# A change to a kernel

A Trainium2 kernel in raw Bass. Each change is traced through the code before it is run; then its result is given, and at the end why.

## The inputs

From the reference program:

~~~python
kernel_name = 'mk_conv_seq_d4_conv_nchw384_r2_b30434'
~~~

The reference program's inputs, by name, type and shape:

~~~text
x: float32 [2, 192, 112, 112]
L0_conv_qkv_w: float32 [192, 576]
L0_conv_proj_w: float32 [192, 192]
L0_conv_proj_b: float32 [192]
L0_conv_ln1_g: float32 [192]
L0_conv_ln1_b: float32 [192]
L0_conv_ln2_g: float32 [192]
L0_conv_ln2_b: float32 [192]
L0_conv_fc1_w: float32 [192, 768]
L0_conv_fc1_b: float32 [768]
L0_conv_fc2_w: float32 [768, 192]
L0_conv_fc2_b: float32 [192]
L1_conv_fusion_w: float32 [192, 384]
L1_conv_fusion_b: float32 [192]
L1_conv_ln_w: float32 [192]
L1_conv_ln_b: float32 [192]
L2_conv_dw_w: float32 [192, 1, 7, 7]
L2_conv_dw_b: float32 [192]
L2_conv_ln_w: float32 [192]
L2_conv_ln_b: float32 [192]
L2_conv_w1: float32 [192, 768]
L2_conv_b1: float32 [768]
L2_conv_grn_gamma: float32 [768]
L2_conv_grn_beta: float32 [768]
L2_conv_w2: float32 [768, 192]
L2_conv_b2: float32 [192]
L3_conv_w_lk: float32 [192, 1, 13, 13]
L3_conv_w_b0: float32 [192, 1, 5, 5]
L3_conv_w_b1: float32 [192, 1, 7, 7]
L3_conv_w_b2: float32 [192, 1, 7, 7]
L3_conv_w_b3: float32 [192, 1, 3, 3]
L3_conv_w_b4: float32 [192, 1, 3, 3]
L3_conv_w_b5: float32 [192, 1, 3, 3]
L3_conv_bn_gamma: float32 [7, 192]
L3_conv_bn_beta: float32 [7, 192]
L3_conv_bn_mean: float32 [7, 192]
L3_conv_bn_var: float32 [7, 192]
~~~

## The kernel

This version passes the check below. Parts that the changes do not touch are left out, as marked.

~~~python
import concourse.bass as bass
from concourse import mybir
from contextlib import ExitStack
F32 = mybir.dt.float32
F32R = mybir.dt.float32r
ALU = mybir.AluOpType
ACT = mybir.ActivationFunctionType
AX = mybir.AxisListType
C = 192
KC = 2
CH = C // KC
HID = 4 * C
MC = HID // 128
IMG, BY, BX = 2, 14, 7
HW = 112
PER = BY * BX
NB = IMG * PER
NP = NB // 2
NS = IMG * BY
NH, HD = 8, 24
ROW = HW * 8
KW = 13
GP = 40
GROWS = 32
GSZ = GROWS * GP
GRUN = 24 * GP
# ... lines 27 to 30 left out
class Step:
    def __init__(self, g, j, unroll):
        self.g, self.j, self.unroll = g, j, unroll
    def ahead(self, k):
        return Step(self.g, self.j + k, self.unroll)
    def blocks(self):
        return [Step(self.g, 2 * self.j + i, 2 * self.unroll) for i in range(2)]
    def back(self, lag):
        return Step(self.g, self.j - lag, self.unroll)
    @property
    def n(self):
        return self.g * self.unroll + self.j
    def upto(self, k):
        return min(self.n + k, NB) if self.fixed else self.n + k
    @property
    def fixed(self):
        return isinstance(self.g, int)
    def reached(self, k):
        return not self.fixed or self.n >= k
    def inside(self, count):
# ... lines 51 to 56 stand in the diff
    assert (count - head) % unroll == 0
    for j in range(head):
        body(Step(0, j, unroll))
    with eng.Fori(0, (count - head) // unroll) as g:
        for j in range(unroll):
            body(Step(g, head + j, unroll))
    for j in range(count, count + lag):
        body(Step(0, j, unroll))
def at_hand(eng, value):
    return value if isinstance(value, int) else eng.snap(eng.to_reg(value))
def view(ap, dims, shift=0):
    return bass.AP(ap.tensor, ap.offset + shift, [list(ap.ap[0])] + [list(d) for d in dims])
def at(ap, i):
    return ap[:, bass.ds(i, 1)].rearrange("p o c -> p (o c)")
def as_f32(ap):
    return ap.bitcast(F32)
def product(nc, out, lhs, rhs, chunks):
    for c in range(chunks):
# ... lines 75 to 77 left out
        last = nc.tensor.matmul(out, ll, rh, start=False, stop=(c == chunks - 1))
    return last
class Scope:
    def __init__(self, nc, tag, stack):
        self.nc, self.tag, self.stack = nc, tag, stack
    def sb(self, name, shape, dtype=F32):
        return self.stack.enter_context(self.nc.sbuf_tensor(f"{self.tag}_{name}", shape, dtype))
    def parts(self, name, shape):
        return self.sb(name + "_hi", shape, F32R), self.sb(name + "_lo", shape, F32R)
    def sem(self, name):
        return self.nc.alloc_semaphore(f"{self.tag}_{name}")
    def sems(self, name, n):
        return [self.sem(f"{name}{i}") for i in range(n)]
def prepare(nc, a, d, stack):
# ... lines 92 to 100 left out
    half = s.sb("half", [CH, KC, 7])
    shift = s.sb("shift", [CH, KC, 7])
    bias = s.sb("bias", [CH, KC])
    zrow = s.sb("zrow", [CH, KC, HW])
    padded = [[s.sb(f"pad{i}{h}", [CH, KC, GSZ]) for h in range(2)] for i in range(2)]
    loaded, var_ok, inv_ok, zeroed, built, biased, stored, chain, cleared = (
        s.sem(x) for x in ("loaded", "var_ok", "inv_ok", "zeroed", "built", "biased", "stored", "chain", "cleared"))
    nload = len(taps) + 1 + 4
    with nc.Block() as block:
        @block.sync
        def _(sp):
# ... lines 112 to 125 left out
            sp.dma_start(d["bias"].rearrange("(k p) -> p k", k=KC), bias[:, :]).then_inc(stored, 16)
            sp.wait_ge(stored, 16 * (2 * IMG + 4 + 1))
        @block.gpsimd
        def _(pool):
            nc.gpsimd.memset(zrow[:, :, :], 0.0).then_inc(zeroed, 1)
            nc.gpsimd.memset(half[:, :, :], -0.5).then_inc(cleared, 1)
            for i in range(2):
                for h in range(2):
                    nc.gpsimd.memset(padded[i][h][:, :, :], 0.0).then_inc(cleared, 1)
            pool.wait_ge(loaded, 16 * nload)
            nc.gpsimd.tensor_scalar(bn[:, 3], bn[:, 3], 1e-5, None, ALU.add).then_inc(var_ok, 1)
            pool.wait_ge(var_ok, 1)
            pool.wait_ge(cleared, 1)
            nc.gpsimd.tensor_tensor(inv[:, :, :], bn[:, 3], half[:, :, :], ALU.pow).then_inc(inv_ok, 1)
        @block.vector
        def _(dve):
            done = [0]
            def then(ins):
                done[0] += 1
                ins.then_inc(chain, 1)
                dve.wait_ge(chain, done[0])
            dve.wait_ge(loaded, 16 * nload)
            dve.wait_ge(inv_ok, 1)
            dve.wait_ge(cleared, 5)
            then(nc.vector.tensor_tensor(inv[:, :, :], inv[:, :, :], bn[:, 0], ALU.mult))
            then(nc.vector.tensor_tensor(shift[:, :, :], inv[:, :, :], bn[:, 2], ALU.mult))
            then(nc.vector.tensor_tensor(shift[:, :, :], bn[:, 1], shift[:, :, :], ALU.subtract))
            nc.vector.reduce_sum(bias[:, :], shift[:, :, :], AX.X).then_inc(biased, 1)
            for k in range(KC):
                then(nc.vector.tensor_scalar(merged[:, k], wt[0][:, k], inv[:, k, 0:1], None, ALU.mult))
                for j in range(1, 7):
                    lo, st = KW // 2 - side[j] // 2 * dilation[j], dilation[j]
                    sub = merged[:, k, lo:KW - lo:st, lo:KW - lo:st]
                    then(nc.vector.scalar_tensor_tensor(sub, wt[j][:, k], inv[:, k, j:j + 1], sub, ALU.mult, ALU.add))
            for i, (src, side_i) in enumerate(((w7, 7), (merged, KW))):
                off = (KW - side_i) // 2
                for h in range(2):
                    for k in range(KC):
                        rows = padded[i][h][:, k, :].rearrange("p (r g) -> p r g", g=GP)[:, GR0 + off:GR0 + off + side_i]
                        then(nc.vector.tensor_copy(rows[:, :, GC0[h] + off:GC0[h] + off + side_i], src[:, k]))
                        if h:
# ... lines 167 to 294 stand in the diff
                    o4 = psPV.rearrange("p (h e c) -> p h e c", h=4, e=2)
                    nc.vector.reciprocal(ri[:, b.buf(2), :].rearrange("p (h e o) -> p h e o", e=2, o=1), o4[:, :, :, HD:HD + 1]).then_inc(q["recip"], 1)
                    dve.wait_ge(q["recip"], b.n + 1)
                    if b.reached(2):
                        dve.wait_ge(q["ot"], b.n - 1)
# ... lines 300 to 426 stand in the diff
                b = t.back(6)
                if b.inside(NB):
                    pe.wait_ge(q["probs"], b.n + 1)
# ... lines 430 to 437 stand in the diff
    def __init__(self, nc, s, X, PS, eps, ring):
        self.nc, self.X, self.eps, self.ring = nc, X, eps, ring
        self.w1 = s.parts("w1", [CH, KC, HID])
        self.b1 = s.sb("b1", [128, MC])
        self.gb = s.sb("gb", [CH, 2, KC])
        self.ident = s.sb("ident", [128, 128])
        self.st = s.sb("st", [128, ring, 6])
        self.mv = s.sb("mv", [128, ring, 2])
        self.ve = s.sb("ve", [128, ring])
        self.rs = s.sb("rs", [128, ring])
        self.small = s.sb("small", [128, 2])
        self.xn = s.sb("xn", [128, 2, C])
        self.h = s.parts("h", [CH, 2, KC * 2, 128])
        self.psU = [PS[:, i, :] for i in range(self.BANKS)]
        self.psT = PS[0:CH, 3, :]
        self.psB = PS[:, 4, 0:MC]
        self.q = {x: s.sem(x) for x in ("ready", "loaded", "w1_ready", "shift", "scaled", "high", "stats", "aggr", "var_ok", "rstd",
                                        "xn_ready", "xt", "h_high", "h_ready", "up", "gelu")}
    def load(self, eng, raw, w, b, g, shift):
        for dst, src in ((raw, w.rearrange("(k p) n -> p k n", k=KC)), (self.b1[:, :], b.rearrange("(m p) -> p m", m=MC)),
                         (self.gb[:, 0, :], g.rearrange("(k p) -> p k", k=KC)), (self.gb[:, 1, :], shift.rearrange("(k p) -> p k", k=KC))):
            eng.dma_start(dst, src).then_inc(self.q["loaded"], 16)
    def constants(self, pool):
        self.nc.gpsimd.memset(self.small[:, 0:1], self.eps).then_inc(self.q["ready"], 1)
        self.nc.gpsimd.memset(self.small[:, 1:2], -0.5).then_inc(self.q["ready"], 1)
        self.nc.gpsimd.memset(self.ident[:, :], 0.0).then_inc(self.q["ready"], 1)
        pool.wait_ge(self.q["ready"], 3)
        self.nc.gpsimd.affine_select(out=self.ident[:, :], in_=self.ident[:, :], compare_op=ALU.not_equal, fill=1.0, base=0,
                                     pattern=[[-1, 128]], channel_multiplier=1).then_inc(self.q["ready"], 1)
        pool.wait_ge(self.q["ready"], 4)
    def shift_bias(self, pe, raw):
        pe.wait_ge(self.q["loaded"], 16 * 4)
# ... lines 470 to 474 left out
        pe.wait_ge(self.q["ready"], 4)
        pe.wait_ge(self.q["w1_ready"], 2)
    def weights(self, dve, raw):
        nc, q = self.nc, self.q
        dve.wait_ge(q["shift"], 1)
        nc.vector.tensor_tensor(self.b1[:, :], self.b1[:, :], self.psB, ALU.add).then_inc(q["w1_ready"], 1)
# ... lines 481 to 487 left out
    def stats(self, dve, b):
        nc, q = self.nc, self.q
        nc.vector.bn_stats(out=self.st[:, b.buf(self.ring), :], in_=at(self.X, b.n)).then_inc(q["stats"], 1)
        reached = at_hand(dve, b.n + 1)
# ... lines 492 to 494 left out
    def rstd(self, pool, b):
# ... lines 496 to 498 left out
        nc.gpsimd.tensor_tensor(self.ve[:, one], self.mv[:, b.buf(self.ring), 1:2], self.small[:, 0:1], ALU.add).then_inc(q["var_ok"], 1)
# ... lines 500 to 502 left out
        nc.gpsimd.tensor_tensor(self.rs[:, one], self.ve[:, one], self.small[:, 1:2], ALU.pow).then_inc(q["rstd"], 1)
# ... lines 504 to 512 left out
    def transpose(self, pe, pair):
        nc, q = self.nc, self.q
        pe.wait_ge(q["xn_ready"], pair.n * 2 + 2)
        if pair.reached(1):
            pe.wait_ge(q["h_ready"], pair.n)
        for k in range(KC):
            for i in range(2):
                at_ = (2 * k + i) * 128
                last = nc.tensor.transpose(self.psT[:, at_:at_ + 128], self.xn[:, i, k * CH:(k + 1) * CH], self.ident[:, :])
        last.then_inc(q["xt"], 1)
# ... lines 523 to 529 left out
    def high(self, act, pair, swapped=False):
# ... lines 531 to 534 left out
        for dst, src in self.pieces(self.h[0], pair, swapped):
            last = nc.scalar.activation(dst, src, ACT.Identity)
        last.then_inc(q["h_high"], 1)
    def low(self, dve, pair, swapped=False):
        nc, q = self.nc, self.q
        dve.wait_ge(q["h_high"], pair.n + 1)
        for (dst, src), (high, _) in zip(self.pieces(self.h[1], pair, swapped), self.pieces(as_f32(self.h[0][:, :, :, :]), pair, swapped)):
# ... lines 542 to 562 left out
def mlp(nc, a, d, X, PS, stack):
# ... lines 564 to 576 left out
    U, HEAD, LAG = 14, 14, 5
    with nc.Block() as block:
# ... lines 579 to 637 left out
        def _(act):
            act.wait_ge(n.q["w1_ready"], 2)
            def body(t):
# ... lines 641 to 644 left out
                if p.inside(NP):
                    act.wait_ge(q["x1t"], p.n + 1)
                    for i, b in enumerate(p.blocks()):
                        if b.reached(2 * BX) and b.buf(BX) == 0:
                            act.wait_ge(stored[b.buf(2 * BX) // BX], b.turn(2 * BX) * 16)
                        for k in range(KC):
                            dst = strip[:, b.buf(2 * BX) // BX, k, :, b.buf(BX) * 16:b.buf(BX) * 16 + 16].rearrange("p r (w c) -> p w r c", w=2)
                            src = psT1[:, (2 * i + k) * 128:(2 * i + k + 1) * 128].rearrange("p (w r c) -> p w r c", w=2, r=8)
# ... lines 653 to 695 left out
def sobel(nc, a, d, X, PS, stack):
# ... lines 697 to 702 left out
    half = s.sb("half", [CH, 8, HW + 1])
# ... lines 704 to 706 left out
    mv = s.sb("mv", [128, BX, 2])
    ve = s.sb("ve", [128, BX])
    rs = s.sb("rs", [128, BX])
    nb = s.sb("nb", [128, BX])
    small = s.sb("small", [128, 2, BX])
    loaded = s.sems("loaded", KC)
    q = {x: s.sem(x) for x in ("wloaded", "ready", "down1", "down2", "ex", "diff", "half", "ey", "fused", "stats", "aggr", "var_ok",
                               "rstd", "shift", "normed", "scaled", "affine", "gelu", "added", "stored")}
    U, HEAD, LAG = 2, 4, 3
    SLAG = 4
    READY = 4
# ... lines 718 to 725 left out
    with nc.Block() as block:
# ... lines 727 to 769 left out
                nc.gpsimd.tensor_tensor(half[:, :, :], diff[:, :, 1:HW + 2], diff[:, :, 0:HW + 1], ALU.add).then_inc(q["half"], 1)
# ... lines 771 to 782 left out
                    nc.gpsimd.tensor_tensor(ve[:, :], mv[:, :, 1], small[:, 0, :], ALU.add).then_inc(q["var_ok"], 1)
# ... lines 784 to 786 left out
                    nc.gpsimd.tensor_tensor(rs[:, :], ve[:, :], small[:, 1, :], ALU.pow).then_inc(q["rstd"], 1)
# ... lines 788 to 792 left out
        def _(dve):
# ... lines 794 to 807 left out
            def body(t):
# ... lines 809 to 824 left out
                done = t.back(3)
# ... lines 826 to 847 left out
            def body(t):
                b = t.back(2)
                if b.inside(NS):
                    act.wait_ge(q["shift"], b.n + 1)
                    act.wait_ge(q["rstd"], b.n + 1)
                    if b.reached(1):
                        act.wait_ge(q["added"], b.n)
                    for j in range(BX):
                        nc.scalar.activation(f[:, j, :], psF(b, j), ACT.Identity, bias=nb[:, j:j + 1], scale=rs[:, j:j + 1]).then_inc(q["normed"], 1)
                    act.wait_ge(q["affine"], b.n + 1)
                    nc.scalar.activation(f[:, :, :], f[:, :, :], ACT.Gelu).then_inc(q["gelu"], 1)
            run_steps(act, NS, U, HEAD, 2, body)
        @block.tensor
        def _(pe):
            pe.wait_ge(q["wloaded"], 64)
            pe.wait_ge(q["ready"], READY)
            def body(t):
                pe.wait_ge(q["ex"], t.n * KC + KC)
                pe.wait_ge(q["ey"], t.n * KC + KC)
                if t.reached(2):
                    pe.wait_ge(q["normed"], t.n * BX - BX)
                for j in range(BX):
                    for e in range(2 * KC):
                        rows = CH + 1 if e == 0 else CH
                        last = nc.tensor.matmul(psF(t, j), edge[0:rows, t.buf(2), e, j, :], wf[0:rows, e, :], start=(e == 0), stop=(e == 2 * KC - 1))
                    last.then_inc(q["fused"], 1)
            run_steps(pe, NS, U, HEAD, 0, body)
def depthwise(nc, tag, turn, q, loaded, taps, bias, X, PS, out, stack):
    s = Scope(nc, tag, stack)
    U, HEAD, LAG, R = 4, 8, 2, 2
    raw = s.sb("raw", [128, U, GRUN])
# ... lines 879 to 889 left out
    with nc.Block() as block:
        @block.sync
        def _(sp):
            sp.dma_start(brow[:, :], bias.partition_broadcast(128)).then_inc(q["bloaded"], 16)
            def body(t):
                b = t.ahead(first)
                if b.reached(U):
                    sp.wait_ge(q["mats_a"], b.n - U + 1)
                    sp.wait_ge(q["mats_b"], b.n - U + 1)
                for h in range(2):
                    src = bass.AP(taps.tensor, taps.offset + h * C * GSZ + t.n * GSZ, [[GP, 8], [1, 8], [1, GRUN]])
                    sp.dma_start(raw[64 * h:64 * h + 64, b.buf(U), :], src).then_inc(loaded[b.buf(U)], 16)
            run_steps(sp, C, U, HEAD, 0, body)
        @block.gpsimd
        def _(pool):
            nc.gpsimd.memset(xs[:, :, :, :], 0.0).then_inc(q["ready"], 1)
            pool.wait_ge(q["ready"], turn + 1)
            def body(t):
# ... lines 908 to 912 left out
                for h in range(2):
                    if h:
                        pool.wait_ge(q["xs_half"], b.n + 1)
                    src = X[64 * h:64 * h + 64, :, bass.ds(t.n, 1)].rearrange("p (y x) o -> p y (x o)", x=BX)
# ... lines 917 to 924 left out
            def body(t):
                b = t.ahead(first)
                if b.reached(R):
                    dve.wait_ge(q["conv"], b.n - R + 1)
                nc.vector.tensor_copy(xc[:, b.buf(R)].rearrange("p i y x -> p (i y x)"), X[:, :, bass.ds(t.n, 1)].rearrange("p b o -> p (b o)"))\
                    .then_inc(q["xc_ready"], 1)
                dve.wait_ge(loaded[b.buf(U)], b.turn(U) * 32 + 32)
                nc.vector.tensor_copy(mats[:, b.buf(R), 0], toeplitz(b, 0)).then_inc(q["mats_a"], 1)
            run_steps(dve, C, U, HEAD, 0, body)
        @block.scalar
        def _(act):
            act.wait_ge(q["bloaded"], 16 * (turn + 1))
            def body(t):
# ... lines 938 to 944 left out
                if c.inside(C):
                    b = c.ahead(first)
                    act.wait_ge(q["conv"], b.n + 1)
                    src = PS[:, b.buf(4), 0:NB]
# ... lines 949 to 963 left out
        def _(pe):
            def body(t):
# ... lines 966 to 972 left out
                src = (xc[:, b.buf(R)], xs[:, b.buf(R)].rearrange("p (i y) x -> p i y x", i=IMG))
# ... lines 974 to 979 left out
def hidden(nc, a, d, X, PS, ss, stack):
    s = Scope(nc, "hid", stack)
    HR = 3
# ... lines 983 to 988 left out
    U, HEAD, LAG = 6, 8, 4
    BY_ACT = 2
    with nc.Block() as block:
# ... lines 992 to 994 left out
            def body(p):
                sp.wait_ge(n.q["gelu"], p.n * n.BANKS + n.BANKS)
                for i, b in enumerate(p.blocks()):
                    sp.dma_start(d["hid"][bass.ds(b.n, 1)].rearrange("o p m t -> (o p) m t"), hid[:, p.buf(HR), :, i * 128:(i + 1) * 128])\
                        .then_inc(stored[p.buf(HR)], 16)
# ... lines 1000 to 1003 left out
        def _(pool):
            n.constants(pool)
            def body(t):
                p = t.back(4)
                if p.inside(NP):
                    for e in range(2):
                        pool.wait_ge(n.q["gelu"], p.n * n.BANKS + n.BANKS)
                        if p.reached(1):
                            pool.wait_ge(q["ss"], p.n * 2 + e - 1)
                        own = MC // 2 - (BY_ACT if e else 0)
                        hb = hid[:, p.buf(HR), e * MC // 2:e * MC // 2 + own, :]
                        nc.gpsimd.tensor_tensor(sq[:, e, 0:own], hb, hb, ALU.mult).then_inc(q["sq"], 1)
                if t.inside(NP):
                    for b in t.blocks():
                        n.rstd(pool, b)
# ... lines 1019 to 1064 left out
            def body(t):
                p = t.back(2)
                if p.inside(NP):
                    n.transpose(pe, p)
                p = t.back(3)
                if p.inside(NP):
                    n.up(pe, p)
            run_steps(pe, NP, U, HEAD, LAG, body)
def response_norm(nc, a, PS, ss, gain2, cvec, stack):
# ... lines 1074 to 1083 left out
    scale = s.sb("scale", [128, IMG, MC])
    psM = PS[:, 0, 0:IMG * MC]
    psC = PS[:, 1, 0:C]
    g = {x: s.sem(x) for x in ("loaded", "ready", "tot", "gx", "sums", "chain", "beta", "const")}
    with nc.Block() as block:
# ... lines 1089 to 1111 left out
        def _(dve):
            done = [0]
            def then(ins):
                done[0] += 1
                ins.then_inc(g["chain"], 1)
                dve.wait_ge(g["chain"], done[0])
# ... lines 1118 to 1131 left out
def project(nc, a, d, X, PS, gain2, cvec, stack):
    s = Scope(nc, "down", stack)
    R = BX
# ... lines 1135 to 1137 left out
    q = {x: s.sem(x) for x in ("resid", "down", "out")}
# ... lines 1139 to 1141 left out
            def body(b):
                if b.reached(R):
                    sp.wait_ge(q["down"], b.n - R + 1)
                sp.dma_start(hid[:, b.buf(R)], d["hid"][bass.ds(b.n, 1)].rearrange("o p m t -> (o p) m t")).then_inc(hloaded[b.buf(R)], 16)
                if b.reached(R):
                    sp.wait_ge(q["out"], b.n - R + 1)
                sp.dma_start(x2[:, b.buf(R), :], d["x2"][bass.ds(b.n, 1)].rearrange("o p c -> (o p) c")).then_inc(xloaded[b.buf(R)], 16)
# ... lines 1149 to 1151 left out
            def body(b):
                pool.wait_ge(xloaded[b.buf(R)], b.turn(R) * 16 + 16)
                nc.gpsimd.tensor_tensor(x2[:, b.buf(R), :], x2[:, b.buf(R), :], cvec[:, :], ALU.add).then_inc(q["resid"], 1)
# ... lines 1155 to 1157 left out
            def body(b):
                dve.wait_ge(q["resid"], b.n + 1)
                dve.wait_ge(q["down"], b.n + 1)
                nc.vector.tensor_tensor(at(X, b.n), PS[:, b.buf(R), 0:C], x2[:, b.buf(R), :], ALU.add).then_inc(q["out"], 1)
# ... lines 1162 to 1165 left out
                def body(b):
                    b = Step(b.g, b.j + img * PER, R)
                    pe.wait_ge(hloaded[b.buf(R)], b.turn(R) * 16 + 16)
                    if b.reached(R):
                        pe.wait_ge(q["out"], b.n - R + 1)
                    for m in range(MC):
                        last = nc.tensor.matmul(PS[:, b.buf(R), 0:C], hid[:, b.buf(R), m, :], gain2[:, img, m, :], start=(m == 0), stop=(m == MC - 1))
                    last.then_inc(q["down"], 1)
                run_steps(pe, PER, R, R, 0, body)
def build(nc, a, out):
# ... lines 1176 to 1178 left out
    d["hid"] = nc.dram_tensor("scratch_hid", [NB, 128, MC, 128], F32, kind="Internal").ap()
    d["taps"] = nc.dram_tensor("scratch_taps", [2, 2, C, GSZ], F32, kind="Internal").ap()
    d["bias"] = nc.dram_tensor("scratch_bias", [C], F32, kind="Internal").ap()
# ... lines 1182 to 1184 left out
    with ExitStack() as whole:
        whole.enter_context(nc.allow_non_contiguous_dma(reason="vectors of 192 to 768 elements, once"))
        X = whole.enter_context(nc.sbuf_tensor("X", [128, NB, C], F32))
        PS = whole.enter_context(nc.psum_tensor("PS", [128, 8, 512], F32))
# ... lines 1189 to 1194 left out
        sems = Scope(nc, "dw", whole)
        convs = ({x: sems.sem(x) for x in ("bloaded", "ready", "mats_a", "mats_b", "xc_ready", "xs_half", "xs_ready", "conv", "result")},
                 sems.sems("loaded", 4))
        with ExitStack() as stack:
            depthwise(nc, "dw7", 0, *convs, d["taps"][0], a["L2_conv_dw_b"], X, PS, None, stack)
        with ExitStack() as both:
            gain2 = both.enter_context(nc.sbuf_tensor("gain2", [128, IMG, MC, C], F32))
            cvec = both.enter_context(nc.sbuf_tensor("cvec", [128, C], F32))
            with nc.sbuf_tensor("ss", [128, NP, MC], F32) as ss:
# ... lines 1204 to 1233 left out
~~~

## The check

Each version is built for the chip and then run in the instruction-level simulator with its race detector on. The run must end, and the outputs must be finite and agree with the reference within bounds. A version can fail by a data race, a semaphore race, a deadlock, NaN or inf, wrong values, a read of memory that it has not written, or a refusal by the build. The simulator fills memory that was never written with NaN and refuses most reads of bytes that still belong to an earlier tile.

## Change 1, to the kernel above

~~~diff
--- before.py
+++ after.py
@@ -51,6 +51,8 @@
         return not self.fixed or 0 <= self.n < count
     def buf(self, ring):
         return self.j % ring
+    def pair(self):
+        return Step(self.g, self.j // 2, self.unroll // 2)
     def turn(self, ring):
         return self.g * (self.unroll // ring) + self.j // ring
 def run_steps(eng, count, unroll, head, lag, body):
@@ -167,128 +169,157 @@
                             n = WRAPC - off
                             then(nc.vector.tensor_copy(rows[:, :, GWRAP + off:GWRAP + off + n], src[:, k, :, 0:n]))
             nc.vector.nop().then_inc(built, 1)
+def split_weights(nc, eng, then, raw_a, raw_b, a_hi, a_lo, b_hi, b_lo):
+    then(nc.vector.tensor_copy(a_hi, raw_a))
+    then(nc.vector.tensor_tensor(a_lo, raw_a, as_f32(a_hi), ALU.subtract))
+    then(nc.vector.tensor_copy(b_hi, raw_b))
+    then(nc.vector.tensor_tensor(b_lo, raw_b, as_f32(b_hi), ALU.subtract))
 def attention(nc, a, d, X, PS, stack):
     s = Scope(nc, "att", stack)
-    XR, XB = 4, 12
-    wqk = s.sb("wqk", [CH, KC, 4, 4, 32])
-    wv = s.sb("wv", [CH, KC, C])
-    wp = s.sb("wp", [CH, KC, C])
-    gb = s.sb("gb", [CH, 2, KC])
-    pb = s.sb("pb", [128, C])
+    XR = 12
+    QK, W = 4 * 128, 4 * 128 + C
+    wa = s.parts("wa", [128, W])
+    wb = s.parts("wb", [128, W])
+    wp = s.sb("wp", [128, KC, C])
+    gb = s.sb("gb", [128, 2, 2])
+    pbrow = s.sb("pbrow", [128, C])
+    qbias = s.sb("qbias", [128, 4])
+    vbias = s.sb("vbias", [CH, KC])
     ident = s.sb("ident", [128, 128])
     x = s.sb("x", [128, XR, C])
     st = s.sb("st", [128, 2, 6])
     mv = s.sb("mv", [128, 4, 2])
     ve = s.sb("ve", [128, 2])
-    rs = s.sb("rs", [128, 4])
-    mhalf = s.sb("mhalf", [128, 1])
+    rs = s.sb("rs", [128, 2])
+    mhalf = s.sb("mhalf", [128, 2])
     xn = s.sb("xn", [128, 2, C])
-    xpb = s.sb("xpb", [128, XB, C])
-    h = s.sb("h", [CH, 2, KC, 128])
-    qk = s.sb("qk", [128, 2, 4, 128])
-    vbd = s.sb("vbd", [128, 6, 2, 4, 2, HD + 1])
+    ha = s.parts("ha", [128, 2, 256])
+    hb = s.sb("hb", [128, 2, 256], F32R)
+    qk = s.sb("qk", [128, 2, 4, 256])
+    vbd = s.sb("vbd", [128, 4, 2, 4, 2, HD + 1])
     mx = s.sb("mx", [128, 2, NH])
-    sd = s.sb("sd", [128, 2, 512])
-    p = s.sb("p", [128, 4, 512])
+    p = s.sb("p", [128, 3, 512])
     pt = s.sb("pt", [128, 2, 4, 128])
     ri = s.sb("ri", [128, 2, NH])
     o = s.sb("o", [128, 2, C])
-    ot = s.sb("ot", [CH, 2, KC, 128])
+    ot = s.sb("ot", [128, 2, KC, 128])
+    raw = p[:, :, :].rearrange("p a b -> p (a b)")[:, 0:2 * W].rearrange("p (s w) -> p s w", s=2)
     psS = PS[:, 0:4, 0:128]
     psPV = PS[:, 0, 128:328]
     psPJ = PS[:, 1, 128:128 + C]
-    psT = PS[0:CH, 7, 0:256]
-    psOT = PS[0:CH, 7, 256:512]
-    psQK = PS[:, 5, :]
+    psOT = PS[0:CH, 2, 128:384]
+    psPT = PS[:, 4, :]
+    psQK = [PS[:, 5, 256 * i:256 * i + 256] for i in range(2)]
     psV = PS[:, 6, 0:C]
-    psPT = PS[:, 4, :]
-    wloaded, ready, loaded = s.sem("wloaded"), s.sem("ready"), s.sems("loaded", XR)
-    names = ("stats", "aggr", "var_ok", "rstd", "xn_ready", "xt", "h_ready", "qk", "qk_ready", "v", "v_ready",
+    psT = PS[:, 7, :]
+    psB = PS[:, 7, 0:4]
+    psVB = PS[0:CH, 7, 8:8 + KC]
+    psPB = PS[96:97, 6, 0:C]
+    wloaded, ready, loaded = s.sem("wloaded"), s.sem("ready"), s.sems("loaded", 4)
+    names = ("cleared", "bias", "bias_kept", "pbias", "weights", "chain",
+             "stats", "aggr", "var_ok", "rstd", "xn_ready", "xt", "h_high", "h_ready", "qk", "qk_ready", "v", "v_ready",
              "scores", "max", "shifted", "probs", "pt", "pt_ready", "pv", "recip", "o_ready", "ot", "ot_ready",
-             "proj", "resid", "xpb_ready")
+             "proj", "resid")
     q = {x: s.sem(x) for x in names}
-    READY = 5 + 6 * 2
+    LOADS = 3 + 3 + 6 + 1 + 1
+    READY = 4 + 4 * 2
     HEAD, LAG, U = 16, 9, 12
     with nc.Block() as block:
         @block.sync
         def _(sp):
-            nc.sync.dma_start(wv[:, :, :], a["L0_conv_qkv_w"].rearrange("(k p) n -> p k n", k=KC)[:, :, 2 * C:3 * C]).then_inc(wloaded, 16)
-            nc.sync.dma_start(wp[:, :, :], a["L0_conv_proj_w"].rearrange("(k p) n -> p k n", k=KC)).then_inc(wloaded, 16)
-            nc.sync.dma_start(gb[:, 0, :], a["L0_conv_ln1_g"].rearrange("(k p) -> p k", k=KC)).then_inc(wloaded, 16)
-            nc.sync.dma_start(gb[:, 1, :], a["L0_conv_ln1_b"].rearrange("(k p) -> p k", k=KC)).then_inc(wloaded, 16)
-            nc.sync.dma_start(pb[:, :], a["L0_conv_proj_b"].partition_broadcast(128)).then_inc(wloaded, 16)
-            sp.wait_ge(ready, 1)
-            for k in range(KC):
-                for ch in range(4):
-                    src = a["L0_conv_qkv_w"][k * CH:(k + 1) * CH, ch * CH:(ch + 1) * CH].rearrange("p (h e) -> p h e", e=HD)
-                    nc.sync.dma_start(wqk[:, k, ch, :, 0:HD], src).then_inc(wloaded, 16)
-            def body(t):
+            w = a["L0_conv_qkv_w"]
+            sp.wait_ge(q["cleared"], 1)
+            for at_, (lo, hi), slot in (((0, 128), (0, 128), 0), ((0, 64), (128, 192), 1), ((64, 128), (128, 192), 1)):
+                sp.dma_start(raw[at_[0]:at_[1], slot, 0:QK].rearrange("p (h e) -> p h e", e=32)[:, :, 0:HD],
+                             w[lo:hi, 0:2 * C].rearrange("p (h e) -> p h e", e=HD)).then_inc(wloaded, 16)
+                sp.dma_start(raw[at_[0]:at_[1], slot, QK:W], w[lo:hi, 2 * C:3 * C]).then_inc(wloaded, 16)
+                for i, name in enumerate(("ln1_g", "ln1_b")):
+                    sp.dma_start(gb[at_[0]:at_[1], i, slot:slot + 1], a["L0_conv_" + name][lo:hi].rearrange("(p o) -> p o", o=1)).then_inc(wloaded, 16)
+            sp.dma_start(wp[0:CH, :, :], a["L0_conv_proj_w"].rearrange("(k p) n -> p k n", k=KC)).then_inc(wloaded, 16)
+            sp.dma_start(pbrow[96:97, :], a["L0_conv_proj_b"].partition_broadcast(1)).then_inc(wloaded, 16)
+            def body(t):
+                freed = at_hand(sp, t.n - XR + 1)
+                if t.reached(4):
+                    sp.wait_ge(q["stats"], t.n - 3)
                 if t.reached(XR):
-                    sp.wait_ge(q["xn_ready"], t.n - XR + 1)
-                    sp.wait_ge(q["xpb_ready"], t.n - XR + 1)
-                sp.dma_start(x[:, t.buf(XR), :], d["x"][bass.ds(t.n, 1)].rearrange("o p c -> (o p) c")).then_inc(loaded[t.buf(XR)], 16)
+                    sp.wait_ge(q["resid"], freed)
+                sp.dma_start(x[:, t.buf(XR), :], d["x"][bass.ds(t.n, 1)].rearrange("o p c -> (o p) c")).then_inc(loaded[t.buf(4)], 16)
             run_steps(sp, NB, U, HEAD, 0, body)
         @block.gpsimd
         def _(pool):
-            nc.gpsimd.memset(wqk[:, :, :, :, :], 0.0).then_inc(ready, 1)
+            nc.gpsimd.memset(p[:, :, :], 0.0).then_inc(q["cleared"], 1)
             nc.gpsimd.memset(mhalf[:, :], -0.5).then_inc(ready, 1)
-            nc.gpsimd.memset(ident[:, :], 0.0).then_inc(ready, 1)
             nc.gpsimd.memset(vbd[:, :, :, :, :, :], 0.0).then_inc(ready, 1)
-            pool.wait_ge(ready, 4)
+            pool.wait_ge(q["cleared"], 1)
+            pool.wait_ge(ready, 2)
+            nc.gpsimd.memset(ot[96:97, :, 0, :], 1.0).then_inc(ready, 1)
+            pool.wait_ge(ready, 3)
+            nc.gpsimd.memset(ident[:, :], 0.0).then_inc(q["cleared"], 1)
+            pool.wait_ge(q["cleared"], 2)
             nc.gpsimd.affine_select(out=ident[:, :], in_=ident[:, :], compare_op=ALU.not_equal, fill=1.0, base=0,
                                     pattern=[[-1, 128]], channel_multiplier=1).then_inc(ready, 1)
-            pool.wait_ge(wloaded, 16 * 13)
-            def body(t):
-                if t.inside(NB):
-                    reached = at_hand(pool, t.n + 1)
-                    pool.wait_ge(ready, READY)
-                    pool.wait_ge(q["aggr"], reached)
-                    nc.gpsimd.tensor_scalar(ve[:, t.buf(2):t.buf(2) + 1], mv[:, t.buf(4), 1:2], 1e-5, None, ALU.add).then_inc(q["var_ok"], 1)
-                    pool.wait_ge(q["var_ok"], t.n + 1)
-                    if t.reached(4):
-                        pool.wait_ge(q["xn_ready"], t.n - 3)
-                    nc.gpsimd.tensor_tensor(rs[:, t.buf(4):t.buf(4) + 1], ve[:, t.buf(2):t.buf(2) + 1], mhalf[:, :], ALU.pow).then_inc(q["rstd"], 1)
-                    if t.reached(XB):
-                        pool.wait_ge(q["resid"], t.n - XB + 1)
-                    nc.gpsimd.tensor_tensor(xpb[:, t.buf(XB), :], x[:, t.buf(XR), :], pb[:, :], ALU.add).then_inc(q["xpb_ready"], 1)
+            def body(t):
+                if t.j % 2 == 0 or not t.inside(NB):
+                    return
+                u = t.pair()
+                both = slice(t.buf(4) - 1, t.buf(4) + 1)
+                reached = at_hand(pool, t.n + 1)
+                pool.wait_ge(ready, READY)
+                pool.wait_ge(q["aggr"], reached)
+                nc.gpsimd.tensor_scalar(ve[:, :], mv[:, both, 1], 1e-5, None, ALU.add).then_inc(q["var_ok"], 1)
+                pool.wait_ge(q["var_ok"], u.n + 1)
+                if t.reached(2):
+                    pool.wait_ge(q["xn_ready"], t.n - 1)
+                nc.gpsimd.tensor_tensor(rs[:, :], ve[:, :], mhalf[:, :], ALU.pow).then_inc(q["rstd"], 1)
+                reached, freed = at_hand(pool, u.n + 1), at_hand(pool, u.n)
+                pool.wait_ge(ready, READY)
+                if u.reached(1):
+                    pool.wait_ge(q["xt"], freed)
+                pool.wait_ge(q["rstd"], reached)
+                for i in range(2):
+                    nc.gpsimd.tensor_scalar(xn[:, i, :], x[:, t.buf(XR) - 1 + i, :], mv[:, t.buf(4) - 1 + i, 0:1], rs[:, i:i + 1],
+                                            ALU.subtract, ALU.mult).then_inc(q["xn_ready"], 1)
             run_steps(pool, NB, U, HEAD, 0, body)
         @block.vector
         def _(dve):
-            dve.wait_ge(ready, 5)
-            for b in range(6):
+            done = [0]
+            def then(ins):
+                done[0] += 1
+                ins.then_inc(q["chain"], 1)
+                dve.wait_ge(q["chain"], done[0])
+            dve.wait_ge(ready, 4)
+            for b in range(4):
                 for e in range(2):
                     nc.vector.memset(vbd[64 * e:64 * e + 64, b, :, :, e, HD:HD + 1], 1.0).then_inc(ready, 1)
-            def body(t):
-                b = t.back(4)
+            dve.wait_ge(q["bias"], 1)
+            then(nc.vector.tensor_copy(qbias[:, :], psB))
+            nc.vector.tensor_copy(vbias[:, :], psVB).then_inc(q["bias_kept"], 1)
+            for i in range(2):
+                then(nc.vector.tensor_scalar(raw[:, i, :], raw[:, i, :], gb[:, 0, i:i + 1], None, ALU.mult))
+            split_weights(nc, dve, then, raw[:, 0, :], raw[:, 1, :], wa[0][:, :], wa[1][:, :], wb[0][:, :], wb[1][:, :])
+            dve.wait_ge(q["pbias"], 1)
+            nc.vector.tensor_tensor(wp[96:97, 0, :], psPB, pbrow[96:97, :], ALU.add).then_inc(q["weights"], 1)
+            def body(t):
+                b = t.back(9)
                 if b.inside(NB):
-                    dve.wait_ge(q["scores"], b.n + 1)
-                    s4 = psS.rearrange("p h (e m) -> p h e m", e=2)
-                    nc.vector.reduce_max(mx[:, b.buf(2), :].rearrange("p (h e) -> p h e", e=2), s4, AX.X).then_inc(q["max"], 1)
-                    dve.wait_ge(q["max"], b.n + 1)
-                    if b.reached(2):
-                        dve.wait_ge(q["probs"], b.n - 1)
-                    nc.vector.tensor_tensor(sd[:, b.buf(2), :].rearrange("p (h e m) -> p h e m", h=4, e=2), s4,
-                                            view(mx[:, b.buf(2), :], [[2, 4], [1, 2], [0, 64]]), ALU.subtract).then_inc(q["shifted"], 1)
-                b = t.back(1)
-                if b.inside(NB):
-                    dve.wait_ge(q["rstd"], b.n + 1)
-                    if b.reached(2):
-                        dve.wait_ge(q["xt"], b.n - 1)
-                    nc.vector.tensor_scalar(xn[:, b.buf(2), :], x[:, b.buf(XR), :], mv[:, b.buf(4), 0:1], rs[:, b.buf(4):b.buf(4) + 1],
-                                            ALU.subtract, ALU.mult).then_inc(q["xn_ready"], 1)
+                    dve.wait_ge(q["proj"], b.n + 1)
+                    nc.vector.tensor_tensor(at(X, b.n), psPJ, x[:, b.buf(XR), :], ALU.add).then_inc(q["resid"], 1)
                 b = t
                 if b.inside(NB):
-                    dve.wait_ge(loaded[b.buf(XR)], 16 * (b.turn(XR) + 1))
+                    dve.wait_ge(loaded[b.buf(4)], 16 * (b.turn(4) + 1))
                     nc.vector.bn_stats(out=st[:, b.buf(2), :], in_=x[:, b.buf(XR), :]).then_inc(q["stats"], 1)
+                    if b.reached(4):
+                        dve.wait_ge(q["xn_ready"], b.n - 3)
                     reached = at_hand(dve, b.n + 1)
                     dve.wait_ge(ready, READY)
                     dve.wait_ge(q["stats"], reached)
                     nc.vector.bn_aggr(out=mv[:, b.buf(4), :], in_=st[:, b.buf(2), :]).then_inc(q["aggr"], 1)
-                b = t.back(9)
-                if b.inside(NB):
-                    dve.wait_ge(q["proj"], b.n + 1)
-                    dve.wait_ge(q["xpb_ready"], b.n + 1)
-                    nc.vector.tensor_tensor(at(X, b.n), psPJ, xpb[:, b.buf(XB), :], ALU.add).then_inc(q["resid"], 1)
+                b = t.back(2)
+                if b.inside(NB) and b.j % 2 == 0:
+                    u = b.pair()
+                    dve.wait_ge(q["h_high"], u.n + 1)
+                    nc.vector.tensor_tensor(ha[1][:, u.buf(2), :], psT[:, 0:256], as_f32(ha[0][:, u.buf(2), :]), ALU.subtract)
+                    nc.vector.tensor_tensor(hb[64:128, u.buf(2), :], psT[0:64, 256:512], as_f32(hb[0:64, u.buf(2), :]), ALU.subtract).then_inc(q["h_ready"], 1)
                 b = t.back(7)
                 if b.inside(NB):
                     dve.wait_ge(q["pv"], b.n + 1)
@@ -300,127 +331,128 @@
                     nc.vector.tensor_tensor(o[:, b.buf(2), :].rearrange("p (e h c) -> p h e c", h=4, e=2), o4[:, :, :, 0:HD],
                                             view(ri[:, b.buf(2), :], [[2, 4], [1, 2], [0, HD]]), ALU.mult).then_inc(q["o_ready"], 1)
                 b = t.back(6)
-                if b.inside(NB):
+                if b.inside(NB) and b.j % 2 == 1:
                     dve.wait_ge(q["pt"], b.n + 1)
                     if b.reached(2):
                         dve.wait_ge(q["pv"], b.n - 1)
                     nc.vector.tensor_copy(pt[:, b.buf(2), :, :].rearrange("p h n -> p (h n)"), psPT).then_inc(q["pt_ready"], 1)
+                b = t.back(5)
+                if b.inside(NB):
+                    dve.wait_ge(q["scores"], b.n + 1)
+                    s4 = psS.rearrange("p h (e m) -> p h e m", e=2)
+                    nc.vector.reduce_max(mx[:, b.buf(2), :].rearrange("p (h e) -> p h e", e=2), s4, AX.X).then_inc(q["max"], 1)
+                    dve.wait_ge(q["max"], b.n + 1)
+                    if b.reached(3):
+                        dve.wait_ge(q["pt"], b.n - 2)
+                    nc.vector.tensor_tensor(p[:, b.buf(3), :].rearrange("p (h e m) -> p h e m", h=4, e=2), s4,
+                                            view(mx[:, b.buf(2), :], [[2, 4], [1, 2], [0, 64]]), ALU.subtract).then_inc(q["shifted"], 1)
             run_steps(dve, NB, U, HEAD, LAG, body)
         @block.scalar
         def _(act):
-            act.wait_ge(wloaded, 16 * 13)
+            act.wait_ge(q["weights"], 1)
             act.wait_ge(ready, READY)
             def body(t):
-                b = t.back(2)
-                if b.inside(NB):
-                    act.wait_ge(q["xt"], b.n + 1)
-                    if b.reached(2):
-                        act.wait_ge(q["v"], b.n - 1)
-                    for k in range(KC):
-                        last = nc.scalar.activation(h[:, b.buf(2), k, :], psT[:, k * 128:(k + 1) * 128],
-                                                    ACT.Identity, bias=gb[:, 1, k:k + 1], scale=gb[:, 0, k:k + 1])
-                    last.then_inc(q["h_ready"], 1)
-                b = t.back(4)
+                b = t.back(6)
                 if b.inside(NB):
                     act.wait_ge(q["shifted"], b.n + 1)
-                    if b.reached(4):
-                        act.wait_ge(q["pt"], b.n - 3)
-                    nc.scalar.activation(p[:, b.buf(4), :], sd[:, b.buf(2), :], ACT.Exp, scale=float(HD) ** -0.5).then_inc(q["probs"], 1)
-                b = t.back(3)
-                if b.inside(NB):
-                    act.wait_ge(q["qk"], b.n + 1)
-                    if b.reached(2):
-                        act.wait_ge(q["scores"], b.n - 1)
-                    nc.scalar.activation(qk[:, b.buf(2), :, :], psQK.rearrange("p (c n) -> p c n", c=4), ACT.Identity).then_inc(q["qk_ready"], 1)
-                    act.wait_ge(q["v"], b.n + 1)
-                    if b.reached(6):
-                        act.wait_ge(q["pv"], b.n - 5)
-                    for w in range(2):
-                        for e in range(2):
-                            src = psV[64 * w:64 * w + 64, :].rearrange("p (e h c) -> p e h c", e=2, h=4)[:, e]
-                            last = nc.scalar.activation(vbd[64 * e:64 * e + 64, b.buf(6), w, :, e, 0:HD], src, ACT.Identity)
-                    last.then_inc(q["v_ready"], 1)
+                    nc.scalar.activation(p[:, b.buf(3), :], p[:, b.buf(3), :], ACT.Exp, scale=float(HD) ** -0.5).then_inc(q["probs"], 1)
+                b = t.back(2)
+                if b.inside(NB) and b.j % 2 == 0:
+                    u = b.pair()
+                    act.wait_ge(q["xt"], u.n + 1)
+                    if u.reached(2):
+                        act.wait_ge(q["qk"], u.n * 2 - 2)
+                        act.wait_ge(q["v"], u.n * 2 - 2)
+                    nc.scalar.activation(ha[0][:, u.buf(2), :], psT[:, 0:256], ACT.Identity)
+                    nc.scalar.activation(hb[0:64, u.buf(2), :], psT[0:64, 256:512], ACT.Identity).then_inc(q["h_high"], 1)
                 b = t.back(8)
                 if b.inside(NB):
                     act.wait_ge(q["ot"], b.n + 1)
                     if b.reached(2):
                         act.wait_ge(q["proj"], b.n - 1)
-                    nc.scalar.activation(ot[:, b.buf(2), :, :], psOT.rearrange("p (k n) -> p k n", k=KC), ACT.Identity).then_inc(q["ot_ready"], 1)
+                    nc.scalar.activation(ot[0:CH, b.buf(2), :, :], psOT.rearrange("p (k n) -> p k n", k=KC), ACT.Identity).then_inc(q["ot_ready"], 1)
+                b = t.back(6)
+                if b.inside(NB) and b.j % 2 == 0:
+                    act.wait_ge(q["pt"], b.n + 1)
+                    if b.reached(2):
+                        act.wait_ge(q["pv"], b.n - 1)
+                    nc.scalar.activation(pt[:, b.buf(2), :, :].rearrange("p h n -> p (h n)"), psPT, ACT.Identity).then_inc(q["pt_ready"], 1)
+                b = t.back(3)
+                if b.inside(NB):
+                    act.wait_ge(q["v"], b.n + 1)
+                    if b.reached(4):
+                        act.wait_ge(q["pv"], b.n - 3)
+                    for w in range(2):
+                        for e in range(2):
+                            src = psV[64 * w:64 * w + 64, :].rearrange("p (e h c) -> p e h c", e=2, h=4)[:, e]
+                            last = nc.scalar.activation(vbd[64 * e:64 * e + 64, b.buf(4), w, :, e, 0:HD], src, ACT.Identity)
+                    last.then_inc(q["v_ready"], 1)
+                    u, half = b.pair(), b.j % 2
+                    act.wait_ge(q["qk"], u.n * 2 + half + 1)
+                    if u.reached(2) and not half:
+                        act.wait_ge(q["scores"], u.n * 2 - 2)
+                    for i in range(2):
+                        ch = 2 * half + i
+                        nc.scalar.activation(qk[:, u.buf(2), ch, :], psQK[i], ACT.Identity, bias=qbias[:, ch:ch + 1]).then_inc(q["qk_ready"], 1)
             run_steps(act, NB, U, HEAD, LAG, body)
         @block.tensor
         def _(pe):
-            pe.wait_ge(wloaded, 16 * 13)
+            pe.wait_ge(wloaded, 16 * LOADS)
+            for ch in range(4):
+                m = slice(ch * 128, ch * 128 + 128)
+                nc.tensor.matmul(psB[:, ch:ch + 1], raw[:, 0, m], gb[:, 1, 0:1], start=True, stop=False)
+                nc.tensor.matmul(psB[:, ch:ch + 1], raw[0:64, 1, m], gb[0:64, 1, 1:2], start=False, stop=True)
+            for k in range(KC):
+                m = slice(QK + k * CH, QK + k * CH + CH)
+                nc.tensor.matmul(psVB[:, k:k + 1], raw[:, 0, m], gb[:, 1, 0:1], start=True, stop=False)
+                last = nc.tensor.matmul(psVB[:, k:k + 1], raw[0:64, 1, m], gb[0:64, 1, 1:2], start=False, stop=True)
+            last.then_inc(q["bias"], 1)
+            pe.wait_ge(q["bias_kept"], 1)
+            for k in range(KC):
+                last = nc.tensor.matmul(psPB, vbias[:, k:k + 1], wp[0:CH, k, :], start=(k == 0), stop=(k == KC - 1))
+            last.then_inc(q["pbias"], 1)
+            pe.wait_ge(q["weights"], 1)
             pe.wait_ge(ready, READY)
-            def body(t):
-                b = t.back(4)
-                if b.inside(NB):
-                    pe.wait_ge(q["qk_ready"], b.n + 1)
-                    if b.reached(1):
-                        pe.wait_ge(q["shifted"], b.n)
-                    if b.reached(6):
-                        pe.wait_ge(q["resid"], b.n - 5)
-                    if b.reached(4):
-                        pe.wait_ge(q["o_ready"], b.n - 3)
-                    for e in range(2):
-                        for w in range(2):
-                            for hh in range(4):
-                                rows = qk[32 * hh:32 * hh + HD, b.buf(2), :, 64 * w:64 * w + 64]
-                                last = nc.tensor.matmul(psS[64 * w:64 * w + 64, hh, 64 * e:64 * e + 64], rows[:, e, :], rows[:, 2 + e, :], start=True, stop=True)
-                    last.then_inc(q["scores"], 1)
+            def terms(u, cols):
+                i = u.buf(2)
+                return ((ha[0][:, i, cols], wa[0]), (ha[0][:, i, cols], wa[1]), (ha[1][:, i, cols], wa[0]), (hb[:, i, cols], wb[0]), (hb[:, i, cols], wb[1]))
+            def body(t):
                 b = t.back(2)
-                if b.inside(NB):
-                    pe.wait_ge(q["xn_ready"], b.n + 1)
-                    if b.reached(1):
-                        pe.wait_ge(q["h_ready"], b.n)
-                    if b.reached(7):
-                        pe.wait_ge(q["ot_ready"], b.n - 6)
-                    for k in range(KC):
-                        last = nc.tensor.transpose(psT[:, k * 128:(k + 1) * 128], xn[:, b.buf(2), k * CH:(k + 1) * CH], ident[:, :])
+                if b.inside(NB) and b.j % 2 == 0:
+                    u = b.pair()
+                    pe.wait_ge(q["xn_ready"], u.n * 2 + 2)
+                    if u.reached(1):
+                        pe.wait_ge(q["h_ready"], u.n)
+                    for i in range(2):
+                        nc.tensor.transpose(psT[:, i * 128:(i + 1) * 128], xn[:, i, 0:128], ident[:, :])
+                        last = nc.tensor.transpose(psT[0:64, 256 + i * 128:256 + (i + 1) * 128], xn[:, i, 128:C], ident[:, :])
                     last.then_inc(q["xt"], 1)
-                b = t.back(3)
-                if b.inside(NB):
-                    pe.wait_ge(q["h_ready"], b.n + 1)
-                    if b.reached(1):
-                        pe.wait_ge(q["qk_ready"], b.n)
-                    for ch in range(4):
-                        for k in range(KC):
-                            last = nc.tensor.matmul(psQK[:, ch * 128:(ch + 1) * 128], wqk[:, k, ch, :, :].rearrange("p h e -> p (h e)"),
-                                                    h[:, b.buf(2), k, :], start=(k == 0), stop=(k == KC - 1))
-                    last.then_inc(q["qk"], 1)
                 b = t.back(9)
                 if b.inside(NB):
                     pe.wait_ge(q["ot_ready"], b.n + 1)
                     if b.reached(1):
                         pe.wait_ge(q["resid"], b.n)
-                    pe.wait_ge(q["shifted"], b.upto(6))
-                    for k in range(KC):
-                        last = nc.tensor.matmul(psPJ, ot[:, b.buf(2), k, :], wp[:, k, :], start=(k == 0), stop=(k == KC - 1))
-                    last.then_inc(q["proj"], 1)
+                    pe.wait_ge(q["shifted"], b.upto(4))
+                    nc.tensor.matmul(psPJ, ot[0:CH + 1, b.buf(2), 0, :], wp[0:CH + 1, 0, :], start=True, stop=False)
+                    nc.tensor.matmul(psPJ, ot[0:CH, b.buf(2), 1, :], wp[0:CH, 1, :], start=False, stop=True).then_inc(q["proj"], 1)
                 b = t.back(7)
                 if b.inside(NB):
                     pe.wait_ge(q["pt_ready"], b.n + 1)
                     pe.wait_ge(q["v_ready"], b.n + 1)
                     if b.reached(1):
                         pe.wait_ge(q["o_ready"], b.n)
-                    pe.wait_ge(q["shifted"], b.upto(4))
+                    pe.wait_ge(q["shifted"], b.upto(2))
                     for w in range(2):
                         for hp in range(4):
                             last = nc.tensor.matmul(psPV[64 * w:64 * w + 64, hp * 50:hp * 50 + 50], pt[:, b.buf(2), hp, 64 * w:64 * w + 64],
-                                                    vbd[:, b.buf(6), w, hp, :, :].rearrange("p e c -> p (e c)"), start=True, stop=True)
+                                                    vbd[:, b.buf(4), w, hp, :, :].rearrange("p e c -> p (e c)"), start=True, stop=True)
                     last.then_inc(q["pv"], 1)
-                b = t.back(3)
-                if b.inside(NB):
-                    if b.reached(1):
-                        pe.wait_ge(q["v_ready"], b.n)
-                    for k in range(KC):
-                        last = nc.tensor.matmul(psV, h[:, b.buf(2), k, :], wv[:, k, :], start=(k == 0), stop=(k == KC - 1))
-                    last.then_inc(q["v"], 1)
                 b = t.back(8)
                 if b.inside(NB):
                     pe.wait_ge(q["o_ready"], b.n + 1)
                     if b.reached(1):
                         pe.wait_ge(q["ot_ready"], b.n)
-                    pe.wait_ge(q["h_ready"], b.upto(7))
+                    pe.wait_ge(q["shifted"], b.upto(3))
                     for k in range(KC):
                         last = nc.tensor.transpose(psOT[:, k * 128:(k + 1) * 128], o[:, b.buf(2), k * CH:(k + 1) * CH], ident[:, :])
                     last.then_inc(q["ot"], 1)
@@ -430,8 +462,44 @@
                     if b.reached(1):
                         pe.wait_ge(q["pt_ready"], b.n)
                     for hp in range(4):
-                        last = nc.tensor.transpose(psPT[:, hp * 128:hp * 128 + 128], p[:, b.buf(4), hp * 128:hp * 128 + 128], ident[:, :])
+                        last = nc.tensor.transpose(psPT[:, hp * 128:hp * 128 + 128], p[:, b.buf(3), hp * 128:hp * 128 + 128], ident[:, :])
                     last.then_inc(q["pt"], 1)
+                b = t.back(5)
+                if b.inside(NB):
+                    u, half = b.pair(), b.j % 2
+                    pe.wait_ge(q["qk_ready"], u.n * 4 + 4)
+                    if b.reached(1):
+                        pe.wait_ge(q["shifted"], b.n)
+                    if b.reached(4):
+                        pe.wait_ge(q["resid"], b.n - 3)
+                    if b.reached(3):
+                        pe.wait_ge(q["ot_ready"], b.n - 2)
+                    if b.reached(2):
+                        pe.wait_ge(q["o_ready"], b.n - 1)
+                    for e in range(2):
+                        for w in range(2):
+                            for hh in range(4):
+                                rows = qk[32 * hh:32 * hh + HD, u.buf(2), :, 128 * half + 64 * w:128 * half + 64 * w + 64]
+                                last = nc.tensor.matmul(psS[64 * w:64 * w + 64, hh, 64 * e:64 * e + 64], rows[:, e, :], rows[:, 2 + e, :], start=True, stop=True)
+                    last.then_inc(q["scores"], 1)
+                b = t.back(3)
+                if b.inside(NB):
+                    u, half = b.pair(), b.j % 2
+                    pe.wait_ge(q["h_ready"], u.n + 1)
+                    if b.reached(1):
+                        pe.wait_ge(q["v_ready"], b.n)
+                    parts = terms(u, slice(128 * half, 128 * half + 128))
+                    for i, (hc, wc) in enumerate(parts):
+                        last = nc.tensor.matmul(psV, hc, wc[:, QK:W], start=(i == 0), stop=(i == 4))
+                    last.then_inc(q["v"], 1)
+                    parts = terms(u, slice(0, 256))
+                    if half or u.reached(1):
+                        pe.wait_ge(q["qk_ready"], u.n * 4 + 2 * half)
+                    for i in range(2):
+                        ch = 2 * half + i
+                        for j, (hc, wc) in enumerate(parts):
+                            last = nc.tensor.matmul(psQK[i], wc[:, ch * 128:ch * 128 + 128], hc, start=(j == 0), stop=(j == 4))
+                    last.then_inc(q["qk"], 1)
             run_steps(pe, NB, U, HEAD, LAG, body)
 class NormUp:
     BANKS = MC // 2
~~~

### Trace

1. The diff, hunk by hunk.
- `Step.pair`: halves `j` and `unroll`.
- Buffers: `wqk`, `wv`, `pb`, `xpb`, `h`, `sd` go. `wa`, `wb`, `ha`, `hb` (F32R), `pbrow`, `qbias`, `vbias` come. `x` has 12 slots, `vbd` 4, `p` 3, and `qk` holds 256 columns. `raw` is a view of `p`.
- PSUM: `psS` banks 0-3, `psPV` 0, `psPJ` 1, `psOT` 2, `psPT` 4, `psQK` 5, `psV` and `psPB` 6, `psT`, `psB` and `psVB` 7.
- SP: new weight loads, and `loaded` has 4 semaphores. Pool: pairwise rstd and `xn`. DVE, ACT, PE: bias folding, hi/lo splits, new step lags.

2. Space. X takes 196*192*4 = 150528 bytes. The attention tensors: `wa`+`wb` 11264, `wp` 1536, `pbrow` 768, `ident` 512, `x` 9216, `xn` 1536, `ha` 4096, `hb` 2048, `qk` 8192, `vbd` 6400, `p` 6144, `pt` 4096, `o` 1536, `ot` 2048, small ones about 272: 59664. The sum is 210192. The Trainium skill's SBUF page gives 224 KiB less 16 KiB of scratch, about 208 KiB. The slack is about 2,600 bytes, which small alignment pads do not consume. Any other tensor held in left-out lines is not visible; the old attention sum was 58236.

3. Load count. Each of three entries issues 1+1+2 DMAs, 12, plus `wp` and `pbrow`: 14. `LOADS = 3 + 3 + 6 + 1 + 1` is 14. `raw` needs 2*704 = 1408 of 1536 words. `sp.wait_ge(q["cleared"], 1)` orders the DMAs after the memset of `p`; the second `cleared` comes only after Pool's own wait for 1. The pad columns 24..31 of each head stay zero.

4. `ready`: `mhalf`, `vbd`, the row of `ot`, `affine_select` make 4; DVE adds 8 after `dve.wait_ge(ready, 4)`. `READY` is 12. No wait can be met by a different mix.

5. Is the bias setup ordered? PE reads unscaled `raw` and `gb`, then increments `bias`. DVE copies `psB` and `psVB`, and only then scales `raw`; the in-place scaling follows `dve.wait_ge(q["bias"], 1)`. PE waits for `bias_kept` before reading `vbias`, and writes bank 6, not 7. The DVE add waits for `pbias`. Each two-matmul group in bank 7 finishes before the next `start=True`, so cleared bits hurt nothing. `psPB` starts at partition 96 with M=1, a legal column tile start. `wp[96:97, 0]` and `ot[96:97, :, 0]` are both written before the K=97 matmul; k=1 uses only 0:CH. ACT later writes only `ot[0:CH]`.

6. Is the arithmetic right? `hb` holds the high part of channels 128..191 in rows 0-63 and the low part in 64-127; slot 1 of `raw` holds those weights twice. So `hb` times both `wb` parts gives all four products, and `ha` has three of four, dropping only low times low. Gamma scales all of W; beta enters through `qbias` for q and k. Softmax rows sum to one, so the v bias passes unchanged, and `vbias[:, k]` against `wp[0:CH, k]` uses the natural channel order that `o` has. The 16 heads of 24, each padded to 32 columns, fill `QK` = 512.

7. The pair steps. Loop `t.j` runs 16..27, so parity is stable; 180/12 = 15 trips. Pool at t=3: `both` = 2:4, u=1, waits `aggr` 4, `xn_ready` 2, `xt` 1. `xn_ready` gains 2 a pair; PE for u=1 waits 4. `bn_aggr` of block 4 waits `xn_ready` 1, freeing `mv` slot 0. These agree.

8. Are `ha` and `hb` overwritten too soon? For u=2 ACT waits `qk` 2 and `v` 2: blocks 0 and 1, which are pair 0, the slot's last user. DVE follows through `h_high`. The first DVE subtract has no increment, but the skill calls VectorE's queue strict FIFO, each op starting after the previous pipeline drains, and `h_ready` sits on the second. The subtract crosses from partition 0 to 64 with one PSUM and one SBUF input, so the two-SBUF-quadrant hazard does not arise.

9. `psQK`: block b waits `qk_ready` 4u+2*half = 2b, everything earlier evacuated. ACT waits `qk` b+1. `qk` slot reuse at u=2 waits `scores` 2, pair 0 finished. Scores wait 4u+4, both halves.

10. Slots of `p` and `vbd`. DVE writes `p` for block 3 after `pt` 1, block 0 transposed. The exp is in place after `shifted`. `vbd` for block 4 waits `pv` 1. The loader at t=12 waits `resid` 1, after `xn` and stats of block 0; at t=4 it waits `stats` 1, so `loaded[0]` has been consumed before its next 16.

11. Is `pt_ready`, raised by ACT for even and DVE for odd blocks, a semaphore race? PE transposes block b+1 only after `pt_ready` reaches b+1, and the copy of b+1 waits `pt` b+2. The increments are chained, so this closes. Bank 4 is also never shared at one moment.

12. Can banks 0-2 collide? In step t, PV(t-7) waits `shifted` through upto(2) to t-5, OT(t-8) through upto(3) to t-5, proj(t-9) through upto(4) to t-5. All issued scores (through t-6) have been read. Scores(t-5) then wait `o_ready` t-6, `ot_ready` t-7, `resid` t-8, which are exactly blocks t-7, t-8, t-9. First trips: scores(2) at t=7 wait for PV(0), scores(3) at t=8 for OT(0), scores(4) at t=9 for proj(0). Tail counts are capped at NB. Bank 7: DVE waits `h_high`, and PE waits `h_ready`.

13. Deadlock in a middle step t. PE starts on `xn_ready` for t-2 and t-1, which depends on DVE step t-1. Proj, PV and OT need step t-1 results. PT(t-6) needs ACT's exp, first in ACT step t, on `shifted` from DVE step t-1. Scores need DVE resid (after proj), ACT ot (after OT) and DVE o (after PV); DVE first passes stats(t), whose load needs `resid` t-11, and `h_high`, whose `xt` PE issued first. ACT passes `qk` t-4, from PE step t-2. V and QK(t-3) come last, as in ACT. DVE's odd PT copy follows PE's PT. No cycle appears. At the end DVE reaches t=204 for block 195.

14. Weighing. Every count, slot and bank guard traced agrees, and the operands are legal. The riskiest access is scores sharing banks 0-2 with PV, OT and proj; `pe.wait_ge(q["o_ready"], b.n - 1)` and its two neighbours close it. Residual risk is the slack of about 2,600 bytes and builder rules not visible. The forecast is a pass.

Verdict before the run: it passes the check (chance of passing: 81 in 100).

### Result

The version passed the check. It also gave the right result on a Trainium2 chip.

## Why change 1 passed

A near version failed with a data race:

~~~text
PsumBankConflict: PSUM bank conflict (core 0): Activation READ(PS) and the earlier PE WRITE(PS) both use PSUM bank 5, partitions 0-31, and nothing orders them: the earlier instruction is PE instruction #33 and engine Activation is only synchronized with PE instructions through #28.
Prior Instruction I-2085 :  PE Matmult out=[dt.float32@PS_set+2816:[[4096, 128], [1, 256]]] in=[dt.float32r@att_hb_set:[[512, 128], [1, 256]], dt.float32r@att_wb_lo_set+128:[[704, 128], [1, 128]]] start_tensor_calc=False stop_tensor_calc=True tile_size=(128, 128) tile_position=(0, 0)  update:S[att_qk]++1
[cut]
~~~

From that version to this one (the hunks that bear on the fault; 3 others are left out):

~~~diff
--- before.py
+++ after.py
@@ -211,5 +211,5 @@
     psPT = PS[:, 4, :]
     psQK = [PS[:, 5, 256 * i:256 * i + 256] for i in range(2)]
-    psV = [PS[:, 6, 256 * i:256 * i + C] for i in range(2)]
+    psV = PS[:, 6, 0:C]
     psT = PS[:, 7, :]
     psB = PS[:, 7, 0:4]
@@ -359,5 +362,5 @@
                     act.wait_ge(q["xt"], u.n + 1)
                     if u.reached(2):
-                        act.wait_ge(q["qk"], u.n * 4 - 4)
+                        act.wait_ge(q["qk"], u.n * 2 - 2)
                         act.wait_ge(q["v"], u.n * 2 - 2)
                     nc.scalar.activation(ha[0][:, u.buf(2), :], psT[:, 0:256], ACT.Identity)
@@ -382,13 +385,13 @@
                     for w in range(2):
                         for e in range(2):
-                            src = psV[b.buf(2)][64 * w:64 * w + 64, :].rearrange("p (e h c) -> p e h c", e=2, h=4)[:, e]
+                            src = psV[64 * w:64 * w + 64, :].rearrange("p (e h c) -> p e h c", e=2, h=4)[:, e]
                             last = nc.scalar.activation(vbd[64 * e:64 * e + 64, b.buf(4), w, :, e, 0:HD], src, ACT.Identity)
                     last.then_inc(q["v_ready"], 1)
                     u, half = b.pair(), b.j % 2
+                    act.wait_ge(q["qk"], u.n * 2 + half + 1)
+                    if u.reached(2) and not half:
+                        act.wait_ge(q["scores"], u.n * 2 - 2)
                     for i in range(2):
                         ch = 2 * half + i
-                        act.wait_ge(q["qk"], u.n * 4 + ch + 1)
-                        if u.reached(2) and ch == 0:
-                            act.wait_ge(q["scores"], u.n * 2 - 2)
                         nc.scalar.activation(qk[:, u.buf(2), ch, :], psQK[i], ACT.Identity, bias=qbias[:, ch:ch + 1]).then_inc(q["qk_ready"], 1)
             run_steps(act, NB, U, HEAD, LAG, body)
@@ -484,20 +487,18 @@
                     u, half = b.pair(), b.j % 2
                     pe.wait_ge(q["h_ready"], u.n + 1)
-                    if b.reached(2):
-                        pe.wait_ge(q["v_ready"], b.n - 1)
+                    if b.reached(1):
+                        pe.wait_ge(q["v_ready"], b.n)
                     parts = terms(u, slice(128 * half, 128 * half + 128))
                     for i, (hc, wc) in enumerate(parts):
-                        last = nc.tensor.matmul(psV[b.buf(2)], hc, wc[:, QK:W], start=(i == 0), stop=(i == 4))
+                        last = nc.tensor.matmul(psV, hc, wc[:, QK:W], start=(i == 0), stop=(i == 4))
                     last.then_inc(q["v"], 1)
                     parts = terms(u, slice(0, 256))
+                    if half or u.reached(1):
+                        pe.wait_ge(q["qk_ready"], u.n * 4 + 2 * half)
                     for i in range(2):
                         ch = 2 * half + i
-                        if half:
-                            pe.wait_ge(q["qk_ready"], u.n * 4 + ch - 1)
-                        elif u.reached(1):
-                            pe.wait_ge(q["qk_ready"], u.n * 4 + ch - 1)
                         for j, (hc, wc) in enumerate(parts):
                             last = nc.tensor.matmul(psQK[i], wc[:, ch * 128:ch * 128 + 128], hc, start=(j == 0), stop=(j == 4))
-                        last.then_inc(q["qk"], 1)
+                    last.then_inc(q["qk"], 1)
             run_steps(pe, NB, U, HEAD, LAG, body)
 class NormUp:
~~~

The easiest place to break was bank 5. `psQK` puts two 256-column halves of that one bank side by side, and without a wait for both channels ACT would read one half while PE could still be filling the other.

The near version raised `qk` after every channel, and ACT waited `u.n * 4 + ch + 1`, so its first read was released when channel 0 was done. The message shows the rest: the PE write at `PS_set+2816`, which is 5*512+256, so `psQK[1]`, with weights at `wb_lo_set+128`, channel 1. ACT was synchronized through #28 and the write is #33, five matmuls later, one channel. The ACT read is likely `psQK[0]`.

Here `last.then_inc(q["qk"], 1)` stands after both channels, and ACT waits `u.n * 2 + half + 1` before either read. In the other direction PE waits `qk_ready` at `u.n * 4 + 2 * half` before either write. The slot guard became `u.n * 2 - 2` to match the new count.

The rule, from the message and the Trainium skill's PSUM page, goes by bank and quadrant, so disjoint columns do not help. The same change took `psV` from two halves of bank 6 to one region, with `v_ready` waited at `b.n`. The older form likely raced too: it was in the near version, but the printed message names only bank 5.

The trace in hindsight. The forecast was right. Step 9 decided it: PE waits 2b, ACT waits b+1, and both recount correctly. Step 14 ranked banks 0-2 as the riskiest, while the near run failed in bank 5. Bank 6, guarded by `v_ready` at `b.n`, was not traced.

Step 8 is false in "each op starting after the previous pipeline drains": the skill says an op that is not held starts earlier. The second subtract is held because its output starts in quadrant 2 and the first's in quadrant 0.

The space sum recounts to 210192, with about 2,600 bytes spare. The pass settles that doubt and the one over unseen builder rules; the left-out tensors behind it stay unprinted.

To carry over. When one PSUM bank is split into column halves that PE writes and ACT reads, check that each read waits for the last write to the bank, and each write for the last read, not just for its own half.
